# Complex linear recurrence, expert-choice feed-forward layers and linear attention in one kernel

A Trainium2 kernel in raw Bass, and a series of changes to it. Each change is traced through the code, then its result is given.

The kernel runs 4096 tokens (two batches of 2048, width 128) through a gated complex recurrence, a routed feed-forward layer, linear attention and a second routed feed-forward layer. Each engine has its own program in a `Block`, and tokens move in eight groups of four 128-token tiles held in `xs`. One SBUF arena is carved several times, so buffers of different phases share columns, and the eight PSUM banks of `ps` are reused from phase to phase. VectorE computes statistics and element work, ScalarE copies and activations, GpSimd part of the scan and of the routing, TensorE the matrix products. Counting semaphores such as `normed`, `xT_ready` and `x1_ready` order the engines, and `Count` settles VectorE and GpSimd against their own earlier instructions.

## The inputs

The reference program's inputs, by name, type and shape:

~~~text
L0_attn_a_x: float32 [2, 2048, 128]
L0_attn_a_w_a: float32 [128, 128]
L0_attn_a_w_x: float32 [128, 128]
L0_attn_a_w_out: float32 [128, 64]
L0_attn_a_mat_v_real: float32 [64, 64]
L0_attn_a_mat_v_imag: float32 [64, 64]
L0_attn_a_last_hidden_real: float32 [64]
L0_attn_a_last_hidden_imag: float32 [64]
L0_attn_b_W_qkv: float32 [384, 128]
L0_attn_b_W_out: float32 [128, 128]
L0_ffn_norm_weight: float32 [128]
L0_ffn_router_weight: float32 [16, 128]
L0_ffn_router_bias: float32 [16]
L0_ffn_fc1_weight: float32 [16, 512, 128]
L0_ffn_fc1_bias: float32 [16, 512]
L0_ffn_fc2_weight: float32 [16, 128, 512]
L0_ffn_fc2_bias: float32 [16, 128]
~~~

## The kernel

This version passes the check below. Parts that the changes do not touch are left out, as marked.

~~~python
from contextlib import ExitStack
import concourse.bass as bass
from concourse import mybir
F32 = mybir.dt.float32
BF16 = mybir.dt.bfloat16
F16 = mybir.dt.float16
I32 = mybir.dt.int32
U32 = mybir.dt.uint32
ALU = mybir.AluOpType
ACT = mybir.ActivationFunctionType
AX = mybir.AxisListType
P = 128
EPS = 1e-5
class Count:
    def __init__(self, engine, sem):
        self.engine, self.sem, self.n = engine, sem, 0
    def did(self, instruction):
        instruction.then_inc(self.sem, 1)
        self.n += 1
    def settle(self):
        self.engine.wait_ge(self.sem, self.n)
    def step(self, instruction):
        self.did(instruction)
        self.settle()
def build(nc, x, wa, wx, wo, vr, vi, vrT, viT, h0r, h0i, wqkvT, woutT, nw, rwT, rb, f1T, f1b, f2T, f2b, out):
    NB, LT, D = x.shape
    INNER = vr.shape[0]
    NTOK = NB * LT
    NT = NTOK // P
    TPG = 4
    NG = NT // TPG
    GW = TPG * P
    NK = LT // GW
    LEVELS = LT.bit_length() - 1
    NE = rwT.shape[1]
    NF = f1T.shape[2]
    FT = NF // P
    CAP = NTOK // NE
    TW = D + NE
    NCH = P // NE
    FIRST = 4
    tab = [nc.dram_tensor(f"tab{f}", [NTOK, TW], F32).ap() for f in range(2)]
    acc = [nc.dram_tensor(f"acc{i}", [NTOK, D], F32).ap() for i in range(2)]
    outf = out.rearrange("b t d -> (b t) d")
    cntd = [nc.dram_tensor(f"cntd{f}", [P, GW], F32).ap() for f in range(2)]
    with ExitStack() as ctx:
        def sb(name, shape, dt=F32):
            return ctx.enter_context(nc.sbuf_tensor(name, shape, dt))
        def sem(name):
            return ctx.enter_context(nc.semaphore(name))
        ps = ctx.enter_context(nc.psum_tensor("ps", [P, 8, GW], F32))
# ... lines 52 to 62 left out
        VV = sb("VV", [INNER, 4, INNER])
        RT = sb("RT", [P, P])
        Rm = sb("Rm", [P, P])
        XX = sb("XX", [P, 2, P])
        Zm = sb("Zm", [P, P])
        BD = sb("BD", [P, 3, P])
# ... lines 69 to 71 left out
        def carve(n):
            off[0] += n
            return arena[:, off[0] - n:off[0]]
        av = carve(2 * LT).rearrange("p (c t) -> p c t", c=2)
        lev = carve(2 * LT).rearrange("p (c t) -> p c t", c=2)
        SS = carve(2 * LT).rearrange("p (c t) -> p c t", c=2)
        cI = SS[:, 0, 0:10 * P].rearrange("p (i d) -> p i d", i=10)
        XN = [[lev[:, 0, 1024:1536], lev[:, 0, 0:512], SS[:, 0, 1280:1792], SS[:, 1, 768:1280]],
              [lev[:, 1, 1024:1536], lev[:, 1, 0:512], SS[:, 1, 256:768], SS[:, 1, 1280:1792]]]
        XN = [[tiles.rearrange("p (t d) -> p t d", d=D) for tiles in row] for row in XN]
        PX = SS[:, 1, 0:2 * P].rearrange("p (i d) -> p i d", i=2)
        XC = carve(2 * (LT + 1)).rearrange("p (c t) -> p c t", c=2)
# ... lines 84 to 89 left out
        MB = tbf[:, 3600:3600 + 3 * 2 * D].rearrange("p (i b d) -> p i b d", i=3, b=NB)
# ... lines 91 to 118 left out
        L = carve(GW)
# ... lines 120 to 131 left out
        RX = 8
        AHEAD = (RX - 1, RX - 2)
        XE = carve(RX * 2 * TW).rearrange("p (r h w) -> p r h w", r=RX, h=2)
# ... lines 135 to 139 left out
        exsum = carve(NT * NE // 2).rearrange("p (t e) -> p t e", e=NE // 2)
        rsum = carve(NT)
        assert off[0] <= 18440
        HD = 8
        NH = D // HD
        wqkv = sb("wqkv", [P, 3, P])
        wou = sb("wou", [P, D])
        sel = sb("sel", [P, 2, 32])
        off[0] = 0
        HW = GW // 2
        qn, Zc, On = (carve(2 * GW).rearrange("p (r t) -> p r t", r=2) for _ in range(3))
        ring = carve((HD + 1) * (GW + 1)).rearrange("p (i t) -> p i t", i=HD + 1)
        vT = carve(2 * GW).rearrange("p (r t) -> p r t", r=2)
        VR = carve(HD * GW).rearrange("p (i t) -> p i t", i=HD)
        qk, own, k_even = (carve(2 * HW).rearrange("p (r t) -> p r t", r=2) for _ in range(3))
        kv_even = carve(6 * HW).rearrange("p (i t) -> p i t", i=6)
        exq, exk = carve(GW), carve(GW)
        rden = carve(TPG * NH)
        rd = carve(2 * GW).rearrange("p (r t e h) -> p r t e h", r=2, t=TPG, h=NH)
        WV, spread_heads = Rm[:, :], RT[:, :]
        assert off[0] <= 18440
        RS = tbf[:, HD * GW:(HD + 1) * GW]
        QS = tbf[:, 0:HD * GW].rearrange("p (i t) -> p i t", i=HD)
        wb_in = sem("wb_in")
        ND = 7
        NORMED = (0, NG, NG + ND, 2 * NG + ND)
        normed_pool, seg_in_pool = sem("normed_pool"), sem("seg_in_pool")
        seg_in_act = sem("seg_in_act")
        q_prod, q_neg, q_exp, q_ready = (sem(n) for n in ("q_prod", "q_neg", "q_exp", "q_ready"))
        k_prod, k_neg, k_exp, k_ready = (sem(n) for n in ("k_prod", "k_neg", "k_exp", "k_ready"))
        v_prod, v_kept, state_ready, z_ready = (sem(n) for n in ("v_prod", "v_kept", "state_ready", "z_ready"))
        vr_in = [sem(f"vr_in{i}") for i in range(HD)]
        kv_ready, qk_ready, own_sum, own_ready, edge = (sem(n) for n in ("kv_ready", "qk_ready", "own_sum", "own_ready", "edge"))
        k_even_ready, kv_even_ready = sem("k_even_ready"), sem("kv_even_ready")
        BY_POOL = (2, 4, 6, 7)
        def even_slot(i):
            return 2 + BY_POOL.index(i) if i in BY_POOL else sum(j not in BY_POOL for j in range(i)) % 2
        kn = ps[:, 3, :]
        def sums_of(r):
            return slice(HW * r + 1, HW * r + HW + 1)
        def last_of(r):
            return slice(HW * r + HW, HW * r + HW + 1)
        def sums_for(j, r):
            a = ring[:, j, HW * r:HW * r + HW + 1]
            return bass.AP(a.tensor, a.offset, [list(a.ap[0]), [1, HW], [1, 2]])
        def by_pairs(v):
            return v.rearrange("p (m t) -> p m t", t=2)
# ... lines 187 to 200 left out
        HALF_NG = NG // 2
# ... lines 202 to 207 left out
        NR = 32
        BITS = 10
        SPLIT = NR - 2
        DCOL = 5 * GW // 8
        NCOUNT = NR + 2
# ... lines 213 to 225 left out
        PAIRS = (3.9,) * 8 + (3.4, 2.2)
        SLOPES = (3.9, 3.4, 2.2)
        N_PAIR, N_LAST = len(PAIRS), 2
        UNITS = [(i, part) for i in range(N_PAIR) for part in ("form", "square", "apply")]
        UNITS += [(i, part) for i in range(N_PAIR, N_PAIR + N_LAST) for part in ("form", "apply")]
        AT_ROOT, AT_FIRST, AT_STEP = 8, 12, 6
        BY_BLOCK = 2
        TOP = 6
        NTOP = LT >> TOP
        STRIDES = [1 << j for j in range(NTOP.bit_length() - 1)]
# ... lines 236 to 241 left out
        def level_done(lv):
            return (NK - 1) * BY_BLOCK + lv
        U_CHUNKS = [(0, GW // 2), (GW // 2, GW // 2)] + [(k * GW, GW) for k in range(1, NK)]
        block = ctx.enter_context(nc.Block())
        NSP = 3
        NACT = 3
        def store_gates(queue, f, q):
            queue.wait_ge(tab_ready, f + 1)
            queue.dma_start(tab[f][q * 1024:(q + 1) * 1024, D:TW].rearrange("(t p) w -> p t w", p=P), tb[:, 8 * q:8 * q + 8, D:TW]
                            ).then_inc(tab_stored, 16)
        def spread_counts(queue, f, c, done):
            queue.dma_start(csg[c * NE:(c + 1) * NE, :].rearrange("q (e t) -> q e t", e=NE),
                            cntd[f][c * NE:(c + 1) * NE, :].rearrange("e (q t) -> q e t", q=NE)).then_inc(done, 16)
        def load_x(queue, g):
            b, k = divmod(g, NK)
            queue.dma_start(xs[:, g * TPG:(g + 1) * TPG, :],
                            x[b, k * GW:(k + 1) * GW, :].rearrange("(t p) d -> p t d", p=P)).then_inc(x_in[g], 16)
        @block.sync
        def _(sp):
# ... lines 261 to 266 left out
            for b in range(NB):
                sp.dma_start(XC[64 * b:64 * b + 64, 0, 0:1], h0r).then_inc(h0_in, 16)
                sp.dma_start(XC[64 * b:64 * b + 64, 1, 0:1], h0i).then_inc(h0_in, 16)
            for i in range(4):
                sp.dma_start(VV[:, i, :], vr if i < 2 else vi).then_inc(wo_in, 16)
            sp.wait_ge(consts, 2)
            for b in range(NB):
                sp.dma_start(MB[64 * b:64 * b + 64, 2, b, :], wo).then_inc(wo_in, 16)
            sp.dma_start(nwc[:, :], nw).then_inc(fb_in, 16)
            sp.dma_start(b1[:, :, :], f1b).then_inc(fb_in, 16)
            for c in range(NCH):
                sp.dma_start(rbc[c * NE:(c + 1) * NE, :], rb).then_inc(fb_in, 16)
            sp.dma_start(wqkv[:, :, :], wqkvT.rearrange("d (i n) -> d i n", i=3)).then_inc(wb_in, 16)
            sp.dma_start(wou[:, :], woutT).then_inc(wb_in, 16)
            sp.wait_ge(consts, 2)
            for i in range(2):
                sp.dma_start(rwp[:, i, i * NE:(i + 1) * NE], rwT).then_inc(router_in, 16)
# ... lines 284 to 290 left out
            def feed(f):
                sp.wait_ge(x1_ready if f == 0 else x3_ready, NG)
                sp.dma_start(b2[:, :, :], f2b.partition_broadcast(P)).then_inc(b2_in, 16)
                for g in range(NG):
                    sp.dma_start((outf if f else acc[0])[g * GW:(g + 1) * GW, :].rearrange("(t p) w -> p t w", p=P),
                                 xs[:, g * TPG:(g + 1) * TPG, :]).then_inc(base_in, 16)
                sp.wait_ge(normed, NORMED[1 + 2 * f] + ND)
                sp.wait_ge(normed_pool, (NG - ND) * (f + 1))
                for q in range(4):
                    sp.dma_start(tab[f][q * 1024:(q + 1) * 1024, 0:D].rearrange("(t p) w -> p t w", p=P), tb[:, 8 * q:8 * q + 8, 0:D]
                                 ).then_inc(tab_stored, 16)
                sp.wait_ge(cnt_ready, f + 1)
                sp.dma_start(cntd[f][:, :], cnt).then_inc(cnt_stored, 16)
                sp.wait_ge(cnt_stored, 16 * (f + 1))
                for c in range(NSP):
                    spread_counts(sp, f, c, seg_in)
                store_gates(sp, f, 0)
                store_gates(sp, f, 1)
                if f:
                    sp.wait_ge(base_in, 16 * NG * 2)
                    sp.wait_ge(out_scattered, 32 * NE)
                    return
                sp.wait_ge(scattered[0], 32 * NE // 2)
                for g in range(NG):
                    sp.dma_start(xs[:, g * TPG:(g + 1) * TPG, :], acc[0][g * GW:(g + 1) * GW, :].rearrange("(t p) w -> p t w", p=P)
                                 ).then_inc(acc_in[g], 16)
                sp.wait_ge(scattered[1], 32 * NE // 2)
                for g in range(NG):
                    sp.dma_start(acc1[:, g * TPG:(g + 1) * TPG, :], acc[1][g * GW:(g + 1) * GW, :].rearrange("(t p) w -> p t w", p=P)
                                 ).then_inc(acc_in[g], 16)
            feed(0)
            for n in range(NG):
                sp.wait_ge(v_kept, n + 1)
                for i in range(HD):
# ... lines 325 to 327 left out
                    rows = vT[e * NH:(e + 1) * NH, n % 2, :]
                    sp.dma_start(VR[:, i, :], rows.rearrange("h (a t) -> h a t", a=1).to_broadcast([NH, HD, GW])).then_inc(vr_in[i], 16)
            feed(1)
        @block.gpsimd
        def _(pool):
            G = Count(pool, gstep)
# ... lines 334 to 336 left out
            pool.affine_select(out=ident[:, :], in_=ident[:, :], compare_op=ALU.not_equal, fill=1.0, base=0,
                               pattern=[[-1, P]], channel_multiplier=1).then_inc(consts, 1)
            pool.memset(zero, 0.0)
            pool.memset(MB, 0.0)
            pool.memset(rwp[:, :, :], 0.0).then_inc(consts, 1)
            pool.wait_ge(consts, 2)
            G.did(pool.memset(same[:, :], 0.0))
            G.did(pool.memset(ione[:, 0:31], 1))
# ... lines 345 to 359 left out
            pool.affine_select(out=differ[:, :], in_=differ[:, :], compare_op=ALU.not_equal, fill=-1.0, base=-1,
                               pattern=[[-1, P]], channel_multiplier=1).then_inc(consts, 1)
            G.step(pool.memset(sel[:, :, :], 0.0))
            for i in range(2):
# ... lines 364 to 366 left out
                last = pool.affine_select(out=half, in_=half, compare_op=ALU.is_ge, fill=0.0, base=HD - 1,
                                          pattern=[[HD, NH]], channel_multiplier=-1)
            last.then_inc(consts, 1)
            scratch = stage.rearrange("p j d -> p (j d)")
            def level(even, odd, B, n):
# ... lines 372 to 378 left out
            for k in range(NK):
# ... lines 380 to 383 left out
                A = av[:, :, k * GW:(k + 1) * GW]
                for i in range(BY_BLOCK):
                    n = GW >> (i + 1)
                    B = lev[:, :, lv_at[i + 1] + k * n:lv_at[i + 1] + (k + 1) * n]
                    level(A[:, :, 0::2], A[:, :, 1::2], B, n)
                    pool.wait_ge(lev_ready, k * BY_BLOCK + i + 1)
                    A = B
            for lv in range(BY_BLOCK + 1, TOP + 1):
                n = LT >> lv
                A = lev[:, :, lv_at[lv - 1]:lv_at[lv - 1] + 2 * n]
                level(A[:, :, 0::2], A[:, :, 1::2], lev[:, :, lv_at[lv]:lv_at[lv] + n], n)
                pool.wait_ge(lev_ready, level_done(lv))
            for j, d in enumerate(STRIDES[:-1]):
                A = over_top[j]
                level(A[:, :, d:NTOP - d], A[:, :, 2 * d:NTOP], over_top[j + 1][:, :, 2 * d:NTOP], NTOP - 2 * d)
                pool.wait_ge(lev_ready, level_done(TOP + j + 1))
            def feed(f):
                pool.wait_ge(zeroed, 16 * NG)
                pool.wait_ge(normed, NORMED[1 + 2 * f] + 1)
                pool.tensor_copy(ident16, ident[:, :]).then_inc(ident16_ready, 1)
                for g in range(ND, NG):
                    for j in range(g * TPG, (g + 1) * TPG):
# ... lines 406 to 467 left out
                for g in range(1, NG, 2):
                    t = slice(g * TPG, (g + 1) * TPG)
                    pool.wait_ge(acc_in[g], 32)
                    pool.tensor_tensor(xs[:, t, :], xs[:, t, :], acc1[:, t, :], ALU.add).then_inc(x_ready_pool, 1)
            feed(0)
            for n in range(NG):
# ... lines 474 to 508 left out
        def _(act):
            for t, src in ((Rm[0:64, 0:64], vr), (Rm[64:128, 64:128], vr), (Rm[0:64, 64:128], vi), (Rm[64:128, 0:64], vi)):
                act.dma_start(t, src).then_inc(inv_in, 16)
            for k in range(NK):
                load_x(act, k)
            act.wait_ge(consts, 1)
            nc.scalar.activation(s_rt[:, 0:1], ident[:, 0:1], ACT.Sqrt)
            act.wait_ge(inv_in, 16 * 8)
            nc.scalar.activation(Zm[:, :], Rm[:, :], ACT.Square, accum_out=nrm[:, 0:1]).then_inc(nw_sq, 1)
            def root(run):
                act.wait_ge(vp_ready, run + 1)
                nc.scalar.activation(s_rt, s_vp, ACT.Sqrt).then_inc(root_ready, 1)
            def keep_xT(run, n, g):
                act.wait_ge(transposed, run * NG + n + 1)
                nc.scalar.activation(xT[:, g * GW:(g + 1) * GW], ps[:, 7, :], ACT.Copy).then_inc(xT_ready, 1)
            done = [0]
            def inverse(upto):
                while done[0] < min(upto, len(UNITS)):
# ... lines 527 to 535 left out
                    else:
                        act.wait_ge(nw_X, i + 1)
                        nc.scalar.activation(XX[:, 0, :], ps[:, 5, 0:P], ACT.Copy).then_inc(nw_new, 1)
                        act.wait_ge(nw_XT, i + 1)
                        nc.scalar.activation(XX[:, 1, :], ps[:, 4, 0:P], ACT.Copy).then_inc(nw_newT, 1)
                    done[0] += 1
            inverse(AT_ROOT)
            root(0)
            inverse(AT_FIRST - 2)
            def roots(k):
                act.wait_ge(mag_ready, k + 1)
                if k >= 1:
                    act.wait_ge(proj_used, k)
                nc.scalar.activation(rt2, mag, ACT.Sqrt).then_inc(rooted, 1)
# ... lines 550 to 552 left out
            for k in range(NK):
# ... lines 554 to 556 left out
                for i, raw in enumerate((av[:, :, k * GW:(k + 1) * GW], XC[:, :, 1 + k * GW:1 + (k + 1) * GW])):
                    act.wait_ge(projected, 2 * k + i + 1)
                    nc.scalar.activation(raw, ps[:, 2 * i:2 * i + 2, :], ACT.Copy).then_inc(raw_ready, 1)
                    inverse(at + 2 * i + 1)
                    if k + 1 < NK:
# ... lines 562 to 564 left out
                    if i == 1:
                        last.then_inc(squared, 1)
                    inverse(at + 2 * i + 2)
                inverse(at + 6)
            roots(NK - 1)
            inverse(len(UNITS))
            act.wait_ge(nw_newT, N_PAIR + N_LAST + 1)
            lo_, hi_ = slice(0, 64), slice(64, 128)
            for to, frm, scale in ((BD[lo_, 0, lo_], XX[lo_, 1, lo_], 1.0), (BD[hi_, 0, hi_], XX[hi_, 1, hi_], 1.0),
                                   (BD[lo_, 1, lo_], XX[lo_, 1, hi_], 1.0), (BD[hi_, 1, hi_], XX[hi_, 1, lo_], -1.0),
                                   (BD[lo_, 2, lo_], XX[lo_, 1, hi_], -1.0), (BD[hi_, 2, hi_], XX[hi_, 1, lo_], 1.0)):
                last = nc.scalar.activation(to, frm, ACT.Copy, scale=scale)
            last.then_inc(bd_ready, 1)
            act.wait_ge(mt_prod, 1)
            for b, r in enumerate((lo_, hi_)):
                nc.scalar.activation(MB[r, 0, b, :], ps[r, 7, 0:D], ACT.Copy)
                last = nc.scalar.activation(MB[r, 1, b, :], ps[r, 7, D:2 * D], ACT.Copy, scale=-1.0)
            last.then_inc(mt_ready, 1)
            for n in range(2 * NK):
                act.wait_ge(ao_ready, n + 1)
                nc.scalar.activation(xrows[:, :, 2 * n:2 * n + 2, :], ps[:, n, :].rearrange("p (t b d) -> p b t d", t=2, b=NB),
                                     ACT.Copy).then_inc(x1_ready, 1)
            def feed(f):
                run = 1 + 2 * f
                root(run)
                act.wait_ge(fb_in, 16 * (2 + NCH))
                for n in range(NG):
                    act.wait_ge(transposed, run * NG + n + 1)
                    nc.scalar.activation(xT[:, n * GW:(n + 1) * GW], ps[:, 6 + n % 2, :], ACT.Copy, scale=nwc[:, 0:1]
                                         ).then_inc(xT_ready, 1)
                act.wait_ge(exp_in, f + 1)
                nc.scalar.activation(exs, exs, ACT.Exp).then_inc(exped, 1)
                act.wait_ge(even_ready, f + 1)
                with act.Fori(0, SPLIT, BITS) as r:
                    for j in range(BITS):
                        act.wait_ge(cand_ready, r + (j + 1 + f * NR))
                        with nc.allow_low_precision(reason="sums of signs up to 256 are exact"):
                            nc.scalar.activation(eq[:, DCOL:GW], even[:, DCOL:GW], ACT.Sign, bias=tk[:, 0:1], scale=-1.0,
                                                 accum_out=sg[:, 0:1]).then_inc(signed, 1)
                if f == 0:
                    act.wait_ge(wb_in, 32)
                    act.wait_ge(consts, 4)
                    nc.scalar.activation(WV.rearrange("p (e h) -> p e h", e=HD), wqkv[:, 2, :].rearrange("p (h e) -> p e h", h=NH), ACT.Copy)
                    nc.scalar.activation(spread_heads.rearrange("p (e h) -> p e h", e=HD),
                                         sel[:, 0:1, 0:NH].to_broadcast([P, HD, NH]), ACT.Copy).then_inc(wv_ready, 1)
                act.wait_ge(cnt_stored, 16 * (f + 1))
                for c in range(NSP, NSP + NACT):
                    spread_counts(act, f, c, seg_in_act)
                store_gates(act, f, 2)
                store_gates(act, f, 3)
                act.wait_ge(seg_diff, f + 1)
                nc.scalar.activation(cd16.rearrange("p (e t) -> p e t", e=NE)[:, :, 0:31],
                                     ps[:, 3, :].rearrange("p (e t) -> p e t", e=NE)[:, :, 0:31], ACT.Copy).then_inc(cd_ready, 1)
                for e in range(NE):
                    n = f * NE + e
                    act.wait_ge(h_prod, n + 1)
                    if n >= 2:
                        act.wait_ge(y_prod, n - 1)
                    for t in range(FT):
                        last = nc.scalar.activation(hT[:, e % 2, t, :],
                                                    ps[:, 2 * (e % 2) + t // 2, (t % 2) * CAP:(t % 2 + 1) * CAP],
                                                    ACT.Gelu, bias=b1[:, e, t:t + 1])
                    last.then_inc(h_ready, 1)
            feed(0)
            root(2)
            def norm(n):
                if n >= 2:
                    act.wait_ge(transposed, 2 * NG + n - 1)
                for t in range(TPG):
                    j = n * TPG + t
                    last = nc.scalar.activation(stage[:, (n % 2) * TPG + t, :], xs[:, j, :], ACT.Identity,
                                                scale=s_r[:, j:j + 1], bias=s_d[:, j:j + 1])
                last.then_inc(normed, 1)
            act.wait_ge(shift_ready, 1)
            def exp_min(prod, bank, ex, ready, neg, exped, n):
                act.wait_ge(prod, n + 1)
                if n >= 1:
                    act.wait_ge(ready, n)
                nc.scalar.activation(ex, ps[:, bank, :], ACT.Relu, scale=-1.0).then_inc(neg, 1)
                act.wait_ge(neg, n + 1)
                nc.scalar.activation(ex, ex, ACT.Exp, scale=-1.0).then_inc(exped, 1)
            def spread(n):
                act.wait_ge(rden_ready, n + 1)
                if n >= 2:
                    act.wait_ge(rep_prod, n - 1)
                nc.scalar.activation(rd[:, n % 2, :, :, :],
                                     rden.rearrange("p (t a h) -> p t a h", t=TPG, a=1).to_broadcast([P, TPG, HD, NH]), ACT.Copy
                                     ).then_inc(rd_ready, 1)
            def keep_spread(n):
                act.wait_ge(rep_prod, n + 1)
                if n >= 1:
                    act.wait_ge(on_ready, n)
                nc.scalar.activation(RS, ps[:, 7, :], ACT.Copy).then_inc(rs_ready, 1)
            def keep_v(n):
                act.wait_ge(v_prod, n + 1)
                if n >= 2:
                    act.wait_ge(state_ready, (n - 1) * HD)
                    act.wait_ge(own_ready, n - 1)
                nc.scalar.activation(vT[:, n % 2, :], ps[:, 2, :], ACT.Copy).then_inc(v_kept, 1)
            def keep_k_even(n):
                act.wait_ge(k_ready, n + 1)
                if n >= 2:
                    act.wait_ge(kv_even_ready, len(BY_POOL) * (n - 1))
                    act.wait_ge(z_ready, n - 1)
                nc.scalar.activation(k_even[:, n % 2, :], kn[:, 0::2], ACT.Copy).then_inc(k_even_ready, 1)
            for n in range(NG + 1):
                if n < NG:
                    act.wait_ge(transposed, 2 * NG + n + 1)
                    nc.scalar.activation(xT[:, n * GW:(n + 1) * GW], ps[:, 5, :], ACT.Copy).then_inc(xT_ready, 1)
                if n < NG:
                    keep_v(n)
# ... lines 676 to 688 left out
        def _(pe):
            pe.wait_ge(consts, 1)
            def transposes(run, n, tiles):
                if run % 2 and n >= ND:
# ... lines 693 to 705 left out
            def inverse(upto):
                while done[0] < min(upto, len(UNITS)):
# ... lines 708 to 710 left out
                    if part == "form":
                        nc.tensor.matmul(ps[:, 6, 0:P], ident[:, :], cI[:, c if pair else 9, :], start=True, stop=False)
                        pe.wait_ge(nw_new, i + 1)
                        nc.tensor.matmul(ps[:, 6, 0:P], RT[:, :], XX[:, 0, :], start=False, stop=True).then_inc(nw_Y, 1)
                    elif part == "square":
                        pe.wait_ge(nw_newT, i + 1)
# ... lines 717 to 721 left out
                        nc.tensor.matmul(ps[:, 4, P:2 * P], Zm[:, :], XX[:, 1, :], start=False, stop=True,
                                         skip_group_check=True).then_inc(nw_mid, 1)
                    else:
                        if pair:
# ... lines 726 to 762 left out
            for c, (t0, w) in enumerate(U_CHUNKS):
                bank = 4 + 2 * (c % 2)
                if c == 1:
                    pe.wait_ge(mt_ready, 1)
                if c >= 2:
                    pe.wait_ge(u_used, c - 1)
                pe.wait_ge(proj_used, (t0 + w - 1) // GW + 1)
                xr, xi = XC[:, 0, t0:t0 + w], XC[:, 1, t0:t0 + w]
                nc.tensor.matmul(ps[:, bank, 0:w], BD[:, 0, :], xr, start=True, stop=False)
                nc.tensor.matmul(ps[:, bank, 0:w], BD[:, 2, :], xi, start=False, stop=True)
                nc.tensor.matmul(ps[:, bank + 1, 0:w], BD[:, 1, :], xr, start=True, stop=False)
                nc.tensor.matmul(ps[:, bank + 1, 0:w], BD[:, 0, :], xi, start=False, stop=True).then_inc(u_ready, 1)
            pe.wait_ge(u_used, len(U_CHUNKS))
            pe.wait_ge(raw_ready, 2 * NK)
            def way_out(n, t, i, lhs):
                return nc.tensor.matmul(ps[:, n, t * 2 * D:(t + 1) * 2 * D], lhs, MB[:, i, :, :].rearrange("p b d -> p (b d)"),
                                        start=(i == 2 and t == 0), stop=(i == 1), skip_group_check=True)
            for n in range(2 * NK):
                for t in range(2):
                    at = (2 * n + t) * P + 1
                    way_out(n, t, 2, XC[:, 0, at:at + P])
                    nc.tensor.matmul(ps[:, n, t * 2 * D:(t + 1) * 2 * D], ident[:, :], xrows[:, :, 2 * n + t, :],
                                     start=False, stop=False, skip_group_check=True)
            for n in range(2 * NK):
                pe.wait_ge(s_ready, n // 2 + 1)
                for t in range(2):
                    at = (2 * n + t) * P
                    for i in range(2):
                        last = way_out(n, t, i, SS[:, i, at:at + P])
                last.then_inc(ao_ready, 1)
            def feed(f):
                run = 1 + 2 * f
                for n in range(NG):
                    transposes(run, n, lambda t: tb[:, n * TPG + t, 0:D])
                pe.wait_ge(router_in, 32)
                pe.wait_ge(xT_ready, run * NG + NG)
                for i in range(2):
                    for c in range(4):
                        g = 2 * c + i
                        last = nc.tensor.matmul(ps[32 * c:32 * c + 32, 0, :], rwp[:, i, :], xT[:, g * GW:(g + 1) * GW],
                                                start=(i == 0), stop=(i == 1), skip_group_check=True)
                last.then_inc(logit_prod, 1)
                pe.wait_ge(logit_ready, f + 1)
                for q in range(TPG):
                    last = nc.tensor.transpose(ps[:, 1, q * P:(q + 1) * P], L[:, q * P:(q + 1) * P], ident[:, :])
                last.then_inc(logit_T, 1)
                def total(k):
# ... lines 810 to 816 left out
                def total_of_both(k):
                    pe.wait_ge(cand_ready, k + f * NR)
                    nc.tensor.matmul(ps[:, 2, 0:1], big[:, :], cf[:, 2:3], start=True, stop=False)
                    pe.wait_ge(counted, k + (f * NCOUNT + 1))
                    nc.tensor.matmul(ps[:, 2, 0:1], big[:, :], cf[:, 0:1], start=False, stop=False)
                    pe.wait_ge(signed, k + f * SPLIT)
                    nc.tensor.matmul(ps[:, 2, 0:1], half_less[:, :], sg[:, 0:1], start=False, stop=True).then_inc(totalled, 1)
# ... lines 824 to 897 left out
            def project_q(m):
                pe.wait_ge(xT_ready, 2 * NG + m + 1)
                if m >= 1:
                    pe.wait_ge(q_ready, m)
                if m >= 2:
                    pe.wait_ge(rden_ready, m - 1)
                nc.tensor.matmul(ps[:, 6, :], wqkv[:, 0, :], xT[:, m * GW:(m + 1) * GW], start=True, stop=True).then_inc(q_prod, 1)
            def project_k(m):
                nc.tensor.matmul(ps[:, 5, :], wqkv[:, 1, :], xT[:, m * GW:(m + 1) * GW], start=True, stop=True).then_inc(k_prod, 1)
            def project_v(m):
                pe.wait_ge(xT_ready, 2 * NG + m + 1)
                if m == 0:
                    pe.wait_ge(wv_ready, 1)
                else:
                    pe.wait_ge(own_ready, m)
                nc.tensor.matmul(ps[:, 2, :], WV, xT[:, m * GW:(m + 1) * GW], start=True, stop=True).then_inc(v_prod, 1)
            def sum_own(n):
                pe.wait_ge(qk_ready, n + 1)
                pe.wait_ge(v_kept, n + 1)
                nc.tensor.matmul(ps[:, 2, 0:HW], spread_heads, qk[:, n % 2, :], start=True, stop=True).then_inc(own_sum, 1)
            def numerator_own(n):
                pe.wait_ge(own_ready, n + 1)
                nc.tensor.matmul(ps[:, 4, 0::2], ident[:, :], own[:, n % 2, :], start=False, stop=False, skip_group_check=True)
# ... lines 921 to 936 left out
            def spread_reciprocals(n):
                pe.wait_ge(rd_ready, n + 1)
                if n >= 1:
                    pe.wait_ge(x3_ready, n)
                for t in range(TPG):
                    last = nc.tensor.matmul(ps[:, 7, t * P:(t + 1) * P], rd[:, n % 2, t, :, :].rearrange("p e h -> p (e h)"), ident[:, :], start=True, stop=True)
                last.then_inc(rep_prod, 1)
            def project_out(n):
                pe.wait_ge(on_ready, n + 1)
                for t in range(TPG):
                    last = nc.tensor.matmul(ps[:, 7, t * P:(t + 1) * P], On[:, n % 2, t * P:(t + 1) * P], wou[:, :],
                                            start=True, stop=True)
                last.then_inc(fin_prod, 1)
            pe.wait_ge(consts, 4)
            pe.wait_ge(wb_in, 32)
            to_xT(0)
            project_v(0)
# ... lines 954 to 975 left out
        def _(dve):
            V = Count(dve, dstep)
            def tt(o, a, b, op):
                return nc.vector.tensor_tensor(o, a, b, op)
            def ts(o, a, s1, s2, op0, op1=None, **kw):
                if op1 is None:
                    return nc.vector.tensor_scalar(o, a, s1, s2, op0, **kw)
                return nc.vector.tensor_scalar(o, a, s1, s2, op0, op1, **kw)
            def stt(o, a, s, b, op0, op1, **kw):
                return nc.vector.scalar_tensor_tensor(o, a, s, b, op0, op1, **kw)
            def stats(g):
                for t in range(TPG):
                    V.did(nc.vector.bn_stats(bst[:, g * TPG + t, :], xs[:, g * TPG + t, :]))
            def scales(run, mul, eps):
                V.settle()
                V.did(tt(s_d, bst[:, :, 1], bst[:, :, 4], ALU.subtract))
                V.did(tt(s_w, bst[:, :, 2], bst[:, :, 5], ALU.add))
                V.step(tt(s_mean, bst[:, :, 1], bst[:, :, 4], ALU.add))
                V.did(nc.vector.tensor_scalar(s_mean, s_mean, 0.5, None, ALU.mult))
                V.step(tt(s_d, s_d, s_d, ALU.mult))
                V.step(nc.vector.scalar_tensor_tensor(s_w, s_d, P / 4.0, s_w, ALU.mult, ALU.add))
                nc.vector.tensor_scalar(s_vp, s_w, mul / P, eps, ALU.mult, ALU.add).then_inc(vp_ready, 1)
                dve.wait_ge(root_ready, run + 1)
                V.step(nc.vector.reciprocal(s_r, s_rt))
                V.step(tt(s_q, s_r, s_r, ALU.mult))
                V.step(tt(s_q, s_q, s_vp, ALU.mult))
                V.step(nc.vector.tensor_scalar(s_q, s_q, -0.5, 1.5, ALU.mult, ALU.add))
                V.step(tt(s_r, s_r, s_q, ALU.mult))
            def normalise(run, n, g, dst):
                for t in range(TPG):
                    j = g * TPG + t
                    last = nc.vector.tensor_scalar(dst(t), xs[:, j, :], s_mean[:, j:j + 1], s_r[:, j:j + 1],
                                                   ALU.subtract, ALU.mult)
                last.then_inc(normed, 1)
            dve.wait_ge(consts, 1)
            V.did(nc.vector.memset(BD[:, :, :], 0.0))
            for i, a in enumerate(SLOPES):
# ... lines 1013 to 1028 left out
            dve.wait_ge(nw_start, 1)
            nc.vector.tensor_scalar(XX[:, 0, :], RT[:, :], nrm[:, 3:4], None, ALU.mult).then_inc(nw_new, 1)
            nc.vector.tensor_scalar(XX[:, 1, :], Rm[:, :], nrm[:, 2:3], None, ALU.mult).then_inc(nw_newT, 1)
            for g in order[1:]:
                dve.wait_ge(x_in[g], 16)
                stats(g)
            scales(0, 1.0, EPS)
            def norm_a(k):
                for b in range(NB):
                    normalise(0, 2 * k + b, b * NK + k, lambda t: XN[b][k][:, t, :])
            def coefficients(k):
# ... lines 1040 to 1048 left out
                X = XC[:, :, 1 + k * GW:1 + (k + 1) * GW]
                V.did(tt(X, X, rt2[:, 1:2, :].to_broadcast([P, 2, GW]), ALU.mult))
                V.step(tt(rec, rec, rt2[:, 0, :], ALU.mult))
                A = av[:, :, k * GW:(k + 1) * GW]
                tt(A, A, rec.rearrange("p (a t) -> p a t", a=1).to_broadcast([P, 2, GW]), ALU.mult).then_inc(proj_used, 1)
            for k in range(NK):
                norm_a(k)
            dve.wait_ge(consts, 3)
            V.step(tt(bits[:, 0:32], ione[:, :], ish[:, :], ALU.logical_shift_left))
            low, shifted = bits[:, 32:33], bits[:, 33:34]
# ... lines 1059 to 1080 left out
            for c, (t0, w) in enumerate(U_CHUNKS):
                H = w // 2
# ... lines 1083 to 1085 left out
                U = ps[:, 4 + 2 * (c % 2):6 + 2 * (c % 2), 0:w]
                times(av[:, 0:1, e], av[:, 1:2, e], H, U[:, :, 0::2], SS[:, :, e], False)
                v = mag[:, :, 0:H]
                tt(v, SS[:, :, e], U[:, :, 1::2], ALU.add).then_inc(u_used, 1)
                dve.wait_ge(u_used, c + 1)
                times(av[:, 0:1, o], av[:, 1:2, o], H, v, SS[:, :, o], False)
            for lv in range(1, TOP):
                s, n = 1 << lv, LT >> (lv + 1)
                dve.wait_ge(lev_ready, level_done(lv))
                A = lev[:, :, lv_at[lv]:lv_at[lv] + 2 * n]
# ... lines 1096 to 1100 left out
            for j, d in enumerate(STRIDES):
                dve.wait_ge(lev_ready, level_done(TOP + j))
                w, s, A = NTOP - d, 1 << TOP, over_top[j]
                ends = SS[:, :, s - 1::s]
                times(A[:, 0:1, d:], A[:, 1:2, d:], w, ends[:, :, 0:w], ends[:, :, d:], True)
            for lv in range(TOP - 1, -1, -1):
                s, n = 1 << lv, (LT >> (lv + 1)) - 1
                A = lev[:, :, lv_at[lv]:lv_at[lv] + 2 * (n + 1)] if lv else av
                part = GW if lv else GW // 2
                for c0 in range(0, n, part):
                    w = min(part, n - c0)
                    q = SS[:, :, 2 * s - 1 + c0 * 2 * s::2 * s][:, :, 0:w]
                    o = SS[:, :, 3 * s - 1 + c0 * 2 * s::2 * s][:, :, 0:w]
                    times(A[:, 0:1, 2 * c0 + 2::2][:, :, 0:w], A[:, 1:2, 2 * c0 + 2::2][:, :, 0:w], w, q, o, True,
                          s_ready if lv == 0 else None, c0 // part + 1)
            for n in range(2 * NK):
                dve.wait_ge(x1_ready, n + 1)
                for j in (2 * n, 2 * n + 1, NT // 2 + 2 * n, NT // 2 + 2 * n + 1):
                    V.did(nc.vector.bn_stats(bst[:, j, :], xs[:, j, :]))
            def feed(f):
                run = 1 + 2 * f
                scales(run, 1.0 + EPS, EPS * EPS)
                dve.wait_ge(zeroed, 16 * NG)
                for g in range(ND):
                    normalise(run, g, g, lambda t: tb[:, g * TPG + t, 0:D])
                dve.wait_ge(logit_prod, f + 1)
                ts(L, ps[:, 0, :], rbc[:, 0:1], None, ALU.add).then_inc(logit_ready, 1)
                dve.wait_ge(logit_ready, f + 1)
                Lu, evenu = L.bitcast(U32), even.bitcast(U32)
                ts(evenu, Lu, 1, 1, ALU.logical_shift_right, ALU.logical_shift_left).then_inc(even_ready, 1)
                dve.wait_ge(logit_T, f + 1)
                lt = ps[:, 1, :].rearrange("p (t e) -> p t e", e=NE)
                ex = exs.rearrange("p (t e) -> p t e", e=NE)
                def over(v):
                    return v.rearrange("p (t e) -> p t e", e=1).to_broadcast([P, NT, NE])
                V.step(nc.vector.tensor_reduce(smx, lt, AX.X, ALU.max))
                tt(ex, lt, over(smx), ALU.subtract).then_inc(exp_in, 1)
# ... lines 1138 to 1169 left out
                T = thr.bitcast(F32)
# ... lines 1171 to 1200 left out
                def onehots(e0, e1):
                    for e in range(e0, e1):
                        last = ts(G16[:, e, :], srow[:, :], csg[:, 32 * e + 31:32 * e + 32], None, ALU.is_lt)
                    return last
# ... lines 1205 to 1226 left out
                def keep_xe(e):
                    n = f * NE + e
                    dve.wait_ge(xe_T, n + 1)
                    if n >= 2:
                        dve.wait_ge(h_prod, n - 1)
                    ts(xeT[:, e % 2, :], ps[:, 4 + e % 2, 0:CAP], nwc[:, 0:1], None, ALU.mult
                       ).then_inc(xeT_ready, 1)
                keep_xe(0)
                keep_xe(1)
                for e in range(NE):
# ... lines 1237 to 1246 left out
                    V.step(tt(y, ps[:, 6 + e % 2, 0:2 * P].rearrange("p (h d) -> p h d", h=2),
                              b2[:, e:e + 1, :].to_broadcast([P, 2, D]), ALU.add))
                    for h in range(2):
                        last = ts(y[:, h, :], y[:, h, :], XE[:, e % RX, h, D + e:D + e + 1], None, ALU.mult)
                    last.then_inc(y_ready, 1)
                if f:
                    return
                for g in range(NG):
                    t = slice(g * TPG, (g + 1) * TPG)
                    if g % 2:
                        dve.wait_ge(x_ready_pool, g // 2 + 1)
                    else:
                        dve.wait_ge(acc_in[g], 32)
                        tt(xs[:, t, :], xs[:, t, :], acc1[:, t, :], ALU.add).then_inc(x_ready, 1)
                        dve.wait_ge(x_ready, g // 2 + 1)
                    stats(g)
            feed(0)
            scales(2, 1.0, EPS)
            V.settle()
            normalise(2, 0, 0, lambda t: stage[:, t, :])
            stt(s_d, s_mean, -1.0, s_r, ALU.mult, ALU.mult).then_inc(shift_ready, 1)
            normalise(2, 1, 1, lambda t: stage[:, TPG + t, :])
            def take_q(n):
                dve.wait_ge(q_exp, n + 1)
                if n >= 2:
                    dve.wait_ge(qs_ready, HD * (n - 1))
                stt(qn[:, n % 2, :], ps[:, 6, :], 0.0, exq, ALU.max, ALU.add).then_inc(q_ready, 1)
            def take_k(n):
                dve.wait_ge(k_exp, n + 1)
                if n >= 1:
                    dve.wait_ge(kv_ready, products(n * HD - 1))
                stt(kn, ps[:, 5, :], 0.0, exk, ALU.max, ALU.add).then_inc(k_ready, 1)
            def take_z(n):
                dve.wait_ge(k_ready, n + 1)
# ... lines 1281 to 1300 left out
            def products(u):
                n, i = divmod(u, HD)
                return n * (2 * HD - len(BY_POOL)) + sum(1 if j in BY_POOL else 2 for j in range(i + 1))
# ... lines 1304 to 1314 left out
            def times_v(n):
                dve.wait_ge(own_sum, n + 1)
                if n >= 2:
                    dve.wait_ge(num_prod, 2 * (n - 1))
                tt(own[:, n % 2, :], ps[:, 2, 0:HW], vT[:, n % 2, 0::2], ALU.mult).then_inc(own_ready, 1)
            def take_den(n):
                dve.wait_ge(den_prod, n + 1)
                if n >= 1:
                    dve.wait_ge(rd_ready, n)
                V.step(ts(rden, ps[:, 6, 0:TPG * NH], 1e-6 * HD ** 0.5, None, ALU.max))
                nc.vector.reciprocal(rden, rden).then_inc(rden_ready, 1)
            def divide(n):
                dve.wait_ge(num_prod, 2 * (n + 1))
                dve.wait_ge(rs_ready, n + 1)
                if n >= 2:
                    dve.wait_ge(fin_prod, n - 1)
                tt(On[:, n % 2, :], ps[:, 4, :], RS, ALU.mult).then_inc(on_ready, 1)
            def add_out(n):
                dve.wait_ge(fin_prod, n + 1)
                row = xs[:, n * TPG:(n + 1) * TPG, :].rearrange("p t d -> p (t d)")
                tt(row, row, ps[:, 7, :], ALU.add).then_inc(x3_ready, 1)
                dve.wait_ge(x3_ready, n + 1)
                stats(n)
# ... lines 1338 to 1364 left out
def kernel(**inputs):
# ... lines 1366 to 1370 left out
    E, F, _ = i["ffn_fc1_weight"].shape
# ... lines 1372 to 1390 left out
    args = {k: nc.dram_tensor(f"in_{k}", v.shape, mybir.dt.from_np(v.dtype), kind="ExternalInput").ap() for k, v in arrays.items()}
    args["out"] = nc.dram_tensor("out_0", arrays["x"].shape, F32, kind="ExternalOutput").ap()
# ... lines 1393 to 1396 left out
~~~

## The check

Each version is built for the chip and then run in the instruction-level simulator with its race detector on. The run must end, and the outputs must be finite and agree with the reference within bounds. A version can fail by a data race (a PSUM bank conflict among them), a semaphore race, a deadlock, NaN or inf, wrong values, a read of memory that it has not written, or a refusal by the build. The simulator fills memory that was never written with NaN and refuses most reads of bytes that still belong to an earlier tile.

## Change 1, to the kernel above

~~~diff
--- before.py
+++ after.py
@@ -775,8 +775,11 @@
             pe.wait_ge(u_used, len(U_CHUNKS))
             pe.wait_ge(raw_ready, 2 * NK)
             def way_out(n, t, i, lhs):
-                return nc.tensor.matmul(ps[:, n, t * 2 * D:(t + 1) * 2 * D], lhs, MB[:, i, :, :].rearrange("p b d -> p (b d)"),
-                                        start=(i == 2 and t == 0), stop=(i == 1), skip_group_check=True)
+                for b in range(NB):
+                    rows, at = slice(64 * b, 64 * b + 64), (2 * t + b) * D
+                    last = nc.tensor.matmul(ps[:, n, at:at + D], lhs[rows, :], MB[rows, i, b, :],
+                                            start=(i == 2 and t == 0 and b == 0), stop=(i == 1), skip_group_check=True)
+                return last
             for n in range(2 * NK):
                 for t in range(2):
                     at = (2 * n + t) * P + 1
~~~

In `way_out`, each full-height matmul becomes two, one per batch, each contracting 64 rows of `lhs` and `MB` into its own `D` columns. Two things are to be checked: whether the single `start` at `t == 0 and b == 0` leaves every column of bank `n` to be overwritten once and then accumulated, and whether the `MB` blocks no longer multiplied hold only zeros.

`start` is true for one matmul per bank, the one with `i == 2`, `t == 0` and `b == 0`. It clears the written bits of the whole 2 KiB bank on all four quadrants. The other three 128-column slices get their first `i == 2` matmul with bits clear and overwrite; the `ident` matmul and `i` 0 and 1 then add. That place holds by itself.

`pool.memset(MB, 0.0)` zeroes every block. The later writes go to `MB[64 * b:64 * b + 64, 2, b, :]`, `MB[r, 0, b, :]` and `MB[r, 1, b, :]`, where `r` is batch `b`'s half. The skipped cross-batch blocks are zero.

What decides is the pair of row tiles. `lhs[rows, :]` starts at partition 0 for `b` 0 and at partition 64 for `b` 1, and both outputs cover partitions 0-127 of bank `n`, in columns 0:128 and 128:256 at first. The Trainium skill's page "PSUM — Partial Sum Buffer" says that different row tiles may not write one bank and quadrant at once, and that software must order them. `pe.wait_ge(raw_ready, 2 * NK)` stands before both matmuls and no wait stands between them, so the first pair in `ps` bank 0 collides.

Verdict: it fails with a data race.

Result: the version failed with a data race.

~~~text
PsumBankConflict: PSUM bank conflict (core 0): PE WRITE(ps) and the earlier PE WRITE(ps) both use PSUM bank 0, partitions 0-31, and nothing orders them: the earlier instruction is PE instruction #176 and engine PE is only synchronized with PE instructions through #175. PSUM collision: two Tensor Engine matmuls from different row tiles (stationary operands at SBUF partitions 0 and 64, tiling mode 64x128) write the same PSUM bank quadrant (partitions 0-127 and 0-127) without ordering. The PE array runs different row tiles of one tiling mode concurrently; on trn2 this is NRT error 1004 (PSUM_COLLISION) at 4 or more fp32 columns per matmul and silently wrong sums at 1-2 columns. Order the two with a semaphore wait, or put them on different banks. (neuron-cc's scheduler fences such pairs, in a pass concourse does not run; Tile serializes the accesses to each PSUM bank.)
[cut]
~~~

## Change 2, to the kernel above

~~~diff
--- before.py
+++ after.py
@@ -601,12 +601,6 @@
                         with nc.allow_low_precision(reason="sums of signs up to 256 are exact"):
                             nc.scalar.activation(eq[:, DCOL:GW], even[:, DCOL:GW], ACT.Sign, bias=tk[:, 0:1], scale=-1.0,
                                                  accum_out=sg[:, 0:1]).then_inc(signed, 1)
-                if f == 0:
-                    act.wait_ge(wb_in, 32)
-                    act.wait_ge(consts, 4)
-                    nc.scalar.activation(WV.rearrange("p (e h) -> p e h", e=HD), wqkv[:, 2, :].rearrange("p (h e) -> p e h", h=NH), ACT.Copy)
-                    nc.scalar.activation(spread_heads.rearrange("p (e h) -> p e h", e=HD),
-                                         sel[:, 0:1, 0:NH].to_broadcast([P, HD, NH]), ACT.Copy).then_inc(wv_ready, 1)
                 act.wait_ge(cnt_stored, 16 * (f + 1))
                 for c in range(NSP, NSP + NACT):
                     spread_counts(act, f, c, seg_in_act)
@@ -636,6 +630,13 @@
                                                 scale=s_r[:, j:j + 1], bias=s_d[:, j:j + 1])
                 last.then_inc(normed, 1)
             act.wait_ge(shift_ready, 1)
+            norm(0)
+            norm(1)
+            act.wait_ge(wb_in, 32)
+            act.wait_ge(consts, 4)
+            nc.scalar.activation(WV.rearrange("p (e h) -> p e h", e=HD), wqkv[:, 2, :].rearrange("p (h e) -> p e h", h=NH), ACT.Copy)
+            nc.scalar.activation(spread_heads.rearrange("p (e h) -> p e h", e=HD),
+                                 sel[:, 0:1, 0:NH].to_broadcast([P, HD, NH]), ACT.Copy).then_inc(wv_ready, 1)
             def exp_min(prod, bank, ex, ready, neg, exped, n):
                 act.wait_ge(prod, n + 1)
                 if n >= 1:
@@ -1263,9 +1264,7 @@
             feed(0)
             scales(2, 1.0, EPS)
             V.settle()
-            normalise(2, 0, 0, lambda t: stage[:, t, :])
             stt(s_d, s_mean, -1.0, s_r, ALU.mult, ALU.mult).then_inc(shift_ready, 1)
-            normalise(2, 1, 1, lambda t: stage[:, TPG + t, :])
             def take_q(n):
                 dve.wait_ge(q_exp, n + 1)
                 if n >= 2:
~~~

ScalarE now normalises the first two groups of run 2 through `norm(0)` and `norm(1)` in place of VectorE, and then fills `WV` and `spread_heads`, formerly filled in `feed(0)`. Two things are to be checked: whether `shift_ready` orders every write of `s_r`, `s_d` and `xs` before those calls read them, and whether `wv_ready` still arrives before TensorE reads `WV` without a circular wait.

In `feed(0)` VectorE waits for `x_ready` after its own additions into even groups of `xs`, and for `x_ready_pool` up to 4 for GpSimd's odd groups. `scales(2, 1.0, EPS)` ends with `V.step(tt(s_r, s_r, s_q, ALU.mult))`, which waits for that write. The next write is `stt(s_d, s_mean, -1.0, s_r, ALU.mult, ALU.mult)`, and it carries `shift_ready` itself. ScalarE passes `act.wait_ge(shift_ready, 1)` with `xs`, `s_r` and `s_d` all final. `norm(0)` and `norm(1)` each raise `normed` once, just as the removed `normalise` calls did, so the count still goes from 15 to 17.

The fill then waits for `wb_in` at 32, from two SP loads, and `consts` at 4, from GpSimd. Neither depends on TensorE's attention work, and `norm` waits on `transposed` only for `n >= 2`. TensorE's `project_v(0)` waits for `xT_ready` at 17 and `wv_ready` at 1. ScalarE makes that `xT` copy behind the fill in its strict FIFO queue, and by its own waits the fill never waits for the projection it releases. `WV` is read only after it is written, and no circle closes.

Verdict: it passes the check.

Result: the version passed the check.

## Change 3, on top of change 2

This one passes the check and is taken as given; a later change starts from it.

~~~diff
--- before.py
+++ after.py
@@ -156,7 +156,7 @@
         exq, exk = carve(GW), carve(GW)
         rden = carve(TPG * NH)
         rd = carve(2 * GW).rearrange("p (r t e h) -> p r t e h", r=2, t=TPG, h=NH)
-        WV, spread_heads = Rm[:, :], RT[:, :]
+        WV, spread_heads = carve(P), carve(P)
         assert off[0] <= 18440
         RS = tbf[:, HD * GW:(HD + 1) * GW]
         QS = tbf[:, 0:HD * GW].rearrange("p (i t) -> p i t", i=HD)
@@ -601,6 +601,12 @@
                         with nc.allow_low_precision(reason="sums of signs up to 256 are exact"):
                             nc.scalar.activation(eq[:, DCOL:GW], even[:, DCOL:GW], ACT.Sign, bias=tk[:, 0:1], scale=-1.0,
                                                  accum_out=sg[:, 0:1]).then_inc(signed, 1)
+                if f == 0:
+                    act.wait_ge(wb_in, 32)
+                    act.wait_ge(consts, 4)
+                    nc.scalar.activation(WV.rearrange("p (e h) -> p e h", e=HD), wqkv[:, 2, :].rearrange("p (h e) -> p e h", h=NH), ACT.Copy)
+                    nc.scalar.activation(spread_heads.rearrange("p (e h) -> p e h", e=HD),
+                                         sel[:, 0:1, 0:NH].to_broadcast([P, HD, NH]), ACT.Copy).then_inc(wv_ready, 1)
                 act.wait_ge(cnt_stored, 16 * (f + 1))
                 for c in range(NSP, NSP + NACT):
                     spread_counts(act, f, c, seg_in_act)
~~~

## Change 4, on top of change 3

~~~diff
--- before.py
+++ after.py
@@ -156,7 +156,7 @@
         exq, exk = carve(GW), carve(GW)
         rden = carve(TPG * NH)
         rd = carve(2 * GW).rearrange("p (r t e h) -> p r t e h", r=2, t=TPG, h=NH)
-        WV, spread_heads = carve(P), carve(P)
+        WV, spread_heads = Rm[:, :], RT[:, :]
         assert off[0] <= 18440
         RS = tbf[:, HD * GW:(HD + 1) * GW]
         QS = tbf[:, 0:HD * GW].rearrange("p (i t) -> p i t", i=HD)
~~~

`WV` and `spread_heads` return from carved arena columns to `Rm` and `RT`, while both fills, in `feed(0)` and after `norm(1)`, stay. Two things are to be checked: whether TensorE reads of `WV` and `spread_heads` are ordered after the second fill although `project_v` waits for `wv_ready` at 1, and whether `Rm` and `RT` have no pending reader when the first fill runs.

`wv_ready` now receives two increments, so `pe.wait_ge(wv_ready, 1)` can be met by the fill in `feed(0)` alone. `project_v(0)` also has `pe.wait_ge(xT_ready, 2 * NG + m + 1)`, which is 17 with `NG` 8. Runs 0 and 1 supply 16. The seventeenth comes from ScalarE's `xT` copy for `n` 0 in `for n in range(NG + 1)`, which stands behind the second fill. The Trainium skill's page "PSUM — Partial Sum Buffer" gives ScalarE a strict FIFO queue, so the read of `WV` follows both fills. `sum_own(0)` waits for `v_kept` at 1, raised by `keep_v(0)` behind that same copy, so its read of `spread_heads` follows too.

`Rm` is read by ScalarE's own `ACT.Square`, by VectorE's in-place negation of one block and by its seed of `XX[:, 1, :]`. `RT` is read by VectorE's two in-place negations, by the seed of `XX[:, 0, :]` and by TensorE's `form` matmul in each of 10 + 2 steps. Before filling `BD`, ScalarE waits for `nw_newT` at 13: one seed and twelve applied steps. Each step's `form` precedes its `apply` on TensorE, whose matmuls complete in program order. All these reads have ended before `feed(0)` begins, and the kernel above already passes with this same fill of `Rm` and `RT` at that place.

Verdict: it passes the check.

Result: the version passed the check.

## Change 5, on top of change 2

~~~diff
--- before.py
+++ after.py
@@ -156,7 +156,7 @@
         exq, exk = carve(GW), carve(GW)
         rden = carve(TPG * NH)
         rd = carve(2 * GW).rearrange("p (r t e h) -> p r t e h", r=2, t=TPG, h=NH)
-        WV, spread_heads = Rm[:, :], RT[:, :]
+        WV, spread_heads = carve(P), carve(P)
         assert off[0] <= 18440
         RS = tbf[:, HD * GW:(HD + 1) * GW]
         QS = tbf[:, 0:HD * GW].rearrange("p (i t) -> p i t", i=HD)
~~~

`WV` and `spread_heads` move from `Rm` and `RT` to newly carved arena columns, and their one fill stays after `norm(1)`. Two things are to be checked: whether every earlier access to the arena bytes under those columns is ordered before the fill, and whether nothing overwrites these bytes before the last `project_v` and `sum_own` have read them.

The attention layout reaches column 17993 after `rd`; `WV` takes 17993 to 18120 and `spread_heads` 18121 to 18248, under the limit of 18440. The fill stands behind ScalarE's own `feed(0)` and `act.wait_ge(shift_ready, 1)`. Before raising that, VectorE waited for `x_ready_pool` at 4, which GpSimd's last addition of `feed(0)` raises, and for `acc_in[g]` at 32. Those reloads follow SP's waits for `scattered[0]` and `scattered[1]` at 256 each, all 32 scatters. What is scattered is `y`, formed from TensorE's final products in `ps[:, 6 + e % 2, 0:2 * P]`. Every engine's use of the arena in `feed(0)` is therefore over.

Within attention, `carve` only advances, so no other buffer of that layout shares these columns. `feed(1)` comes later: SP enters it on `x3_ready` at 8, and GpSimd on `normed` at 24, after VectorE's run 3 scales. `add_out(7)` needs `project_out(7)`, which needs `divide(7)`, whose sums include `numerator_own(7)`. That needs `times_v(7)`, hence `sum_own(7)`, hence `v_kept` at 8 and `project_v(7)`. The last reads precede any reuse.

Verdict: it passes the check.

Result: the version passed the check.
